# A change to a kernel

A Trainium2 kernel in raw Bass. Each change is traced through the code before it is run; then its result is given, and at the end why.

## The inputs

From the reference program:

~~~python
kernel_name = 'mk_prb_d1_jaxref_r4_80b870'
_drawn_inputs = setup_inputs
def setup_inputs(seed: int=0):
    np.random.seed(seed)
    _w = jnp.asarray
    def _L0_attn_setup():
        import jax, jax.numpy as jnp
        import numpy as np
        HEADS = 32
        key = jax.random.key(seed)
        ks = jax.random.split(key, 5)
        H = 1024
        B, S = (2, 512)
        w_scale = 1.0 / np.sqrt(H)
        return {'x': jax.random.normal(ks[0], (B, S, H), dtype=jnp.float32), 'attn_qkvw': jax.random.normal(ks[1], (H, 3 * H), dtype=jnp.float32) * w_scale, 'attn_qkvb': jax.random.normal(ks[2], (3 * H,), dtype=jnp.float32) * 0.02, 'attn_ow': jax.random.normal(ks[3], (H, H), dtype=jnp.float32) * w_scale, 'attn_ob': jax.random.normal(ks[4], (H,), dtype=jnp.float32) * 0.02}
    _L0_attn_in = _L0_attn_setup()
    def _L0_ffn_setup():
        import jax, jax.numpy as jnp
        import numpy as np
        IN_F = 1024
        OUT_F = 1024
        RANK = 8
        NUM_EXPERTS = 64
        TOP_K = 16
        ROUTER_DIM = 16
        ALPHA = 32
        SCALING = ALPHA / TOP_K
        BOTTLENECK = NUM_EXPERTS * RANK
        key = jax.random.key(seed)
        ks = jax.random.split(key, 5)
        x = jax.random.normal(ks[0], (4, 1024, IN_F), dtype=jnp.float32)
        bound_a = float(np.sqrt(6.0 / IN_F))
        A_w = jax.random.uniform(ks[1], (BOTTLENECK, IN_F), jnp.float32, -bound_a, bound_a)
        B_w = jax.random.normal(ks[2], (OUT_F, BOTTLENECK), dtype=jnp.float32) * 0.02
        Wq_w = jax.random.normal(ks[3], (ROUTER_DIM, IN_F), dtype=jnp.float32) * 0.02
        keys = jax.random.normal(ks[4], (NUM_EXPERTS, ROUTER_DIM), dtype=jnp.float32) * 0.01
        return {'x': x, 'A_w': A_w, 'B_w': B_w, 'Wq_w': Wq_w, 'keys': keys}
    _L0_ffn_in = _L0_ffn_setup()
    _d = {'L0_attn_x': _L0_attn_in['x'], 'L0_attn_attn_qkvw': _L0_attn_in['attn_qkvw'], 'L0_attn_attn_qkvb': _L0_attn_in['attn_qkvb'], 'L0_attn_attn_ow': _L0_attn_in['attn_ow'], 'L0_attn_attn_ob': _L0_attn_in['attn_ob'], 'L0_ffn_A_w': _L0_ffn_in['A_w'], 'L0_ffn_B_w': _L0_ffn_in['B_w'], 'L0_ffn_Wq_w': _L0_ffn_in['Wq_w'], 'L0_ffn_keys': _L0_ffn_in['keys']}
    _x0 = _d['L0_attn_x']
    _d['L0_attn_x'] = jax.random.normal(jax.random.fold_in(jax.random.key(seed), 1), (1, 2048, 1024), dtype=_x0.dtype)
    del _x0
    return _d
def setup_inputs(seed=0):
    import zlib
    import numpy as np
    out = dict(_drawn_inputs(seed))
    spreads = {}
    factors = {'L0_attn_attn_qkvb': 2.833, 'L0_attn_attn_ob': 2.885}
    for name, (base, spread) in spreads.items():
        noise = np.random.default_rng([zlib.crc32(name.encode()), seed]).standard_normal(out[name].shape)
        drawn = base * np.exp(spread * noise) if base else spread * noise
        out[name] = jnp.asarray(drawn.astype(out[name].dtype))
    for name, factor in factors.items():
        out[name] = (out[name] * factor).astype(out[name].dtype)
    return out
~~~

## The kernel

This version passes the check below. Parts that the changes do not touch are left out, as marked.

~~~python
from contextlib import ExitStack
import concourse.bass as bass
from concourse import mybir
F32 = mybir.dt.float32
F32R = mybir.dt.float32r
ALU = mybir.AluOpType
ACT = mybir.ActivationFunctionType
AX_X = mybir.AxisListType.X
P = 128
T = 2048
D = 1024
HEADS = 32
HD = D // HEADS
SCALE = HD ** -0.5
EPS = 1e-5
KT = D // P
TT = T // P
NQ = 512
QB = T // NQ
CHUNK = NQ // P
EXPERTS = 64
RANK = 8
BOTTLENECK = EXPERTS * RANK
# ... lines 24 to 28 left out
Z_BLOCKS = BOTTLENECK // P
Z0 = 1 + QK_BLOCKS
BLOCKS = Z0 + Z_BLOCKS
WROW = KT * P + 1
WSLOT = (KT * P // HD + 1) * HD
V_TILES = 8
V_GROUPS = (D // NQ) * (TT // V_TILES)
V_STEPS = V_GROUPS * KT
V_SLOTS = 4
PACK = 3 * HD
BASE_TILE = 0
CHAIN_TILES = [3, 6, 9, 12, 14]
POOL_TILES = [1, 2, 4, 5, 7, 8, 10, 11, 13, 15]
POOL_ORDER = [2, 3, 4, 5, 6, 7, 8, 9, 10, 11, 12, 13, 15, 14]
LAST_CHAIN_TILES = [3, 6, 9]
LAST_POOL_TILES = [1, 2, 4, 5, 7, 8, 10]
LAST_POOL_ORDER = [2, 3, 4, 5, 6, 7, 8, 9, 10]
LAST_ONES_TILES = [11, 12, 13, 14, 15]
LAST = HEADS - 1
SLOTS = 3
RING = 8
LEAD = 4
TRANSPOSED_AT = TT - LEAD + 1
WIDE_FROM = (HEADS - 2, TT - LEAD)
SUMS_AT, RECIPROCAL_AT = 6, 9
OUT_KT = KT + Z_BLOCKS
# ... lines 55 to 67 stand in the diff
        def sem(name):
            return ctx.enter_context(nc.semaphore(name))
        xhi = sb("xhi", [P, KT, T], F32R)
        xlo = sb("xlo", [P, KT, T], F32R)
        wraw = sb("wraw", [P, 2, WSLOT])
        whi = sb("whi", [P, 2, KT * P], F32R)
        wlo = sb("wlo", [P, 2, KT * P], F32R)
        ident = sb("ident", [P, P])
        keys = sb("keys", [2 * ROUTER, EXPERTS])
        vbias = v01[:, :, :, :].rearrange("p u t c -> p (u t c)")
        stats = sb("stats", [P, CHUNK, 2, 6])
        mv = sb("mv", [P, CHUNK, 2])
        std = sb("std", [P, CHUNK, 2])
        top = sb("top", [P, TT, 16])
        gsum = sb("gsum", [P, TT, 2])
        row_max0 = sb("first_row_max", [P, TT])
        neg_max0 = sb("first_neg_max", [TT, P])
        ps = ctx.enter_context(nc.psum_tensor("ps_a", [P, 8, NQ], F32))
        ps_flat = ps[:, :, :].rearrange("p b n -> p (b n)")
        x_in = stage[:, :].rearrange("p (s d) -> p s d", s=CHUNK)
        xn = ehi[:, :, :].rearrange("p u (v d) -> p (u v) d", v=2)
        qr_t = elo[0:2 * ROUTER, 1, :]
        sc_flat = stage[:, T:T + TT * EXPERTS]
        sc = sc_flat.rearrange("p (t e) -> p t e", e=EXPERTS)
# ... lines 92 to 133 left out
        rows1_done = sem("rows1_done")
        max0_ready = sem("max0_ready")
        max0_free = sem("max0_free")
        rowmax0_ready = sem("rowmax0_ready")
        flip0_ready = sem("flip0_ready")
        neg0_ready = sem("neg0_ready")
        negmax0_loaded = sem("negmax0_loaded")
        kq1_loaded = sem("kq1_loaded")
# ... lines 142 to 145 left out
            return 2 * nb + blk + 1 if isinstance(blk, int) and blk < 2 else quarter(blk, nb)
        def hi_count(blk, nb):
            return 4 * blk + nb - 3
        def v_slot(w, n):
            r = n % V_SLOTS
            return w[:, 1 - r // 2, r % 2 * NQ:(r % 2 + 1) * NQ]
        def v_step(n):
            return (KT - 1 + V_TILES) * (n // KT) + (n % KT + 1 if n % KT < KT - 1 else KT - 1 + V_TILES)
        def v_tile(g, j):
            return (KT - 1 + V_TILES) * g + KT + j
        def v_place(g):
            return divmod(g, TT // V_TILES)
        QK_STORED = 32 * QK_BLOCKS // 2
        V_STORED = 16 * V_GROUPS
        v_out = elo[:, :, :].rearrange("p u (v d) -> p (u v) d", v=CHUNK)
        w_router = whi[:, 0, 0:2 * KT * ROUTER].rearrange("p (k m) -> p k m", k=KT)
        raw_router = wraw[:, 0, 0:KT * P].rearrange("p (k m) -> p k m", m=P)
        def router_bank(c):
            return c + 1 if c < QB - 1 else 4
        def transposed(t):
            u = t % 2
            return ps[:, 4 + 2 * u:6 + 2 * u, :].rearrange("p b (k n) -> p (b k) n", n=P)
        def pair(i):
            return [(u, 2 * i + u + 1) for u in range(2)]
# ... lines 170 to 175 stand in the diff
        @block.sync
        def _(sp):
            def load_w(blk, slot):
                sp.dma_start(wraw[:, slot, 0:WROW], wcat[bass.ds(blk, 1), :, :].rearrange("a p n -> (a p) n")) \
                    .then_inc(w_loaded[slot], 16)
            def load_gates(b, u):
                for r in range(RANK):
                    sp.dma_start(gates[r::RANK, u, :], gate_scr[16 * b:16 * b + 16, :]) \
                        .then_inc(gates_loaded[u], 16)
            def store_qk(blk, u):
                row = (blk - 1) * P
                for part, ev in ((0, ehi), (1, elo)):
                    sp.dma_start(qk_scr[part, bass.ds(row, P), :], ev[:, u, :]).then_inc(stored[u], 16)
            for t in range(CHUNK):
                sp.dma_start(x_in[:, t, :], x[t * P:(t + 1) * P, :]).then_inc(x_loaded[t], 16)
            load_w(0, 0)
            load_w(1, 1)
            sp.dma_start(keys[:, :], keys_t).then_inc(keys_loaded, 16)
            sp.dma_start(vbias, vb.partition_broadcast(P)).then_inc(vbias_loaded, 16)
            with sp.Fori(1, QB) as c:
                for t in range(CHUNK):
                    sp.wait_ge(xn_ready, CHUNK * c + t - CHUNK + 1)
                    sp.dma_start(x_in[:, t, :], x[bass.ds((CHUNK * c + t) * P, P), :]).then_inc(x_loaded[t], 16)
            sp.wait_ge(wlo_done, 1)
# ... lines 200 to 210 left out
            def load_v(n):
                half, k = v_place(n // KT)[0], n % KT
                sp.dma_start(v_slot(wraw, n), wv[k * P:(k + 1) * P, half * NQ:(half + 1) * NQ]) \
                    .then_inc(vw_loaded[n % V_SLOTS], 16)
            def store_v(q):
# ... lines 216 to 218 left out
                sp.dma_start(v_scr[t * P:(t + CHUNK) * P, half * NQ:(half + 1) * NQ].rearrange("(j p) c -> p j c", p=P),
# ... lines 220 to 225 left out
            for n in range(V_SLOTS, V_STEPS):
# ... lines 227 to 232 left out
                if n == V_SLOTS + 3:
                    for u in range(2):
                        sp.wait_ge(stored[u], QK_STORED)
                    for row, dst in ((0, qp0), (D, kp0)):
                        for r, hl in enumerate((0, 0, 1) if row == 0 else (0, 1, 0)):
                            sp.dma_start(dst[r * HD:(r + 1) * HD, :].bitcast(F32), qk_scr[hl, row:row + HD, :]) \
                                .then_inc(kq0_loaded, 16)
                if n % KT == 0 and n // KT >= 2:
                    for q in range(2):
                        store_v(2 * (n // KT) - 4 + q)
# ... lines 243 to 249 left out
            for h in range(2):
                sp.dma_start(v01[:, h, :, :], v_scr[:, h * HD:(h + 1) * HD].rearrange("(t p) c -> p t c", p=P)) \
                    .then_inc(v01_loaded, 16)
            for b in range(Z_BLOCKS - 1):
                blk, u = Z0 + b, b % 2
                sp.wait_ge(lo_done, quarter(blk, 3))
                for half in range(2):
                    c = slice(half * T // 2, (half + 1) * T // 2)
                    sp.dma_start(cz_scr[b * P:(b + 1) * P, c], elo[:, u, c]).then_inc(stored[u], 16)
# ... lines 259 to 261 left out
            def load_head_1(dst, row, parts):
                for r, hl in enumerate(parts):
                    sp.dma_start(dst[r * HD:(r + 1) * HD, 0, :].bitcast(F32), qk_scr[hl, row:row + HD, :]) \
                        .then_inc(kq1_loaded, 16)
            load_head_1(k12, D + HD, (0, 1, 0))
            sp.wait_ge(stored[0], QK_STORED + V_STORED + 32 * 2)
            load_head_1(q12, HD, (0, 0, 1))
            sp.wait_ge(neg0_ready, 1)
            sp.dma_start(qp0[PACK:PACK + 1, :].bitcast(F32), neg_max0[:, :]).then_inc(negmax0_loaded, 16)
            b, u = Z_BLOCKS - 1, (Z_BLOCKS - 1) % 2
            for nb in range(QB):
                c = slice(nb * NQ, (nb + 1) * NQ)
                sp.wait_ge(lo_done, quarter(Z0 + b, nb))
                sp.dma_start(cz_scr[b * P:(b + 1) * P, c], elo[:, u, c]).then_inc(z3_stored, 16)
            sp.wait_ge(v01_loaded, 16 * 2)
            sp.wait_ge(kq1_loaded, 16 * 6)
# ... lines 278 to 280 left out
        def _(pool):
# ... lines 282 to 285 left out
            def split(blk, slot):
                pool.wait_ge(whi_done, blk + 1)
                pool.tensor_tensor(wlo[:, slot, :], wraw[:, slot, 0:KT * P], whi[:, slot, :].bitcast(F32),
# ... lines 289 to 297 left out
            for n in range(V_STEPS):
# ... lines 299 to 301 left out
                if n == KT:
# ... lines 303 to 305 left out
                    pool.memset(qk0[PACK:P, :, :].bitcast(F32), 0.0).then_inc(ones0_done, 1)
# ... lines 307 to 312 left out
            pool.wait_ge(lo_done, quarter(Z0 + Z_BLOCKS - 2, 3))
            pool.memset(k12[PACK:P, 0, :].bitcast(F32), 0.0).then_inc(rows1_done, 1)
            pool.wait_ge(rows1_done, 1)
            pool.memset(k12[PACK:PACK + 1, 0, :].bitcast(F32), 1.0).then_inc(rows1_done, 1)
            pool.wait_ge(rows1_done, 2)
            pool.wait_ge(stored[0], QK_STORED + V_STORED + 32 * 2)
            pool.memset(q12[PACK:P, 0, :].bitcast(F32), 0.0).then_inc(rows1_done, 1)
            pool.wait_ge(rows1_done, 3)
        @block.tensor
        def _(pe):
            pe.wait_ge(ident_done, 2)
            def transpose_x(n):
# ... lines 325 to 327 left out
                for k in range(KT):
                    last = pe.transpose(ps[:, 4 + 2 * (t % 2) + k // 4, (k % 4) * P:(k % 4 + 1) * P],
                                        xn[:, t, k * P:(k + 1) * P], ident[:, :])
                last.then_inc(xt_ready, 1)
            def router(c):
                pe.wait_ge(wlo_done, 1)
                pe.wait_ge(xlo_done, CHUNK * (c + 1))
                tk = slice(c * NQ, (c + 1) * NQ)
                for k in range(KT):
                    for xx in (xhi, xlo):
                        last = pe.matmul(ps[0:2 * ROUTER, router_bank(c), :], w_router[:, k, :], xx[:, k, tk],
                                         start=(k == 0 and xx is xhi), stop=(k == KT - 1 and xx is xlo))
                last.then_inc(mm_ready, 1)
            def first_block(c, ks):
# ... lines 342 to 344 left out
                tk = slice(c * NQ, (c + 1) * NQ)
                for k in ks:
                    wk = slice(k * P, (k + 1) * P)
                    for i, (w, xx) in enumerate(((whi, xhi), (whi, xlo), (wlo, xhi))):
                        last = pe.matmul(ps[:, c, :], w[:, 1, wk], xx[:, k, tk],
                                         start=(k == 0 and i == 0), stop=(k == KT - 1 and i == 2))
                if ks[-1] == KT - 1:
                    last.then_inc(mm_ready, 1)
            def project(slot, nb):
                n = 0
                tk = bass.ds(nb * NQ, NQ)
                for k in range(KT):
                    wk = slice(k * P, (k + 1) * P)
                    for w, xx in ((whi, xhi), (whi, xlo), (wlo, xhi)):
                        last = pe.matmul(ps_flat[:, tk], w[:, slot, wk], xx[:, k, tk],
                                         start=(n == 0), stop=(n == 3 * KT - 1))
# ... lines 361 to 369 left out
            for c in range(QB - 1):
                transpose_x(CHUNK * (c + 1))
                router(c)
                for i, ks in enumerate((range(0, 3), range(3, 6), range(6, KT))):
# ... lines 374 to 376 left out
            first_block(QB - 1, range(KT))
            pe.wait_ge(lo_done, quarter(0, 3))
            pe.wait_ge(keys_loaded, 16)
            for t in range(TT):
                last = pe.matmul(ps[:, 6 + t // 8, (t % 8) * EXPERTS:(t % 8 + 1) * EXPERTS],
# ... lines 382 to 385 left out
            for t in range(TT):
                last = pe.transpose(ps[0:EXPERTS, 4 + t // 4, (t % 4) * P:(t % 4 + 1) * P], sc[:, t, :], ident[:, :])
# ... lines 388 to 390 left out
                    qk_block(u, blk)
            pe.wait_ge(gate_t_ready, 1)
            for n in range(V_STEPS):
                g, k = divmod(n, KT)
                pe.wait_ge(vlo_done, n + 1)
                for j in range(V_TILES):
                    if k == 0 and g >= 1:
                        pe.wait_ge(v_taken, V_TILES * (g - 1) + j + 1)
                    elif k == 0 and j < QB:
                        pe.wait_ge(lo_done, quarter(Z0 - 1, j))
                    t = V_TILES * v_place(g)[1] + j
                    for i, (xx, w) in enumerate(((xhi, whi), (xlo, whi), (xhi, wlo))):
                        last = pe.matmul(ps[:, j, :], xx[:, k, t * P:(t + 1) * P], v_slot(w, n),
                                         start=(k == 0 and i == 0), stop=(k == KT - 1 and i == 2))
                    if k == KT - 1:
                        last.then_inc(v_ready, 1)
                if k < KT - 1:
                    last.then_inc(v_ready, 1)
            def maximum0(t, b):
                n = QB * t + b
                if n == 0:
                    pe.wait_ge(kq0_loaded, 16 * 6)
                    pe.wait_ge(ones0_done, 2)
                    pe.wait_ge(v_taken, V_TILES * V_GROUPS)
# ... lines 415 to 420 stand in the diff
                for nb in range(QB):
                    if z == 0:
                        pe.wait_ge(v_taken, V_TILES * (V_GROUPS - 1) + nb + 1)
# ... lines 424 to 429 stand in the diff
                        for w, xx in ((whi, xhi), (whi, xlo), (wlo, xhi)):
                            last = pe.matmul(ps[:, nb, :], w[:, (z + 1) % 2, wk], xx[:, k, tk],
                                             start=(n == 0), stop=(n == 3 * KT - 1))
# ... lines 433 to 438 stand in the diff
                            pe.transpose(ps[0:TT, 4, 0:P], row_max0[:, :], ident[:, :]).then_inc(flip0_ready, 1)
                    last.then_inc(mm_ready, 1)
        @block.scalar
        def _(act):
            def round_w(blk, slot, loads):
                act.wait_ge(w_loaded[slot], 16 * loads)
                wait(act, mm_ready, product(blk - 2, 3) if not isinstance(blk, int) or blk >= 2 else 0)
                act.activation(whi[:, slot, :], wraw[:, slot, 0:KT * P], ACT.Copy).then_inc(whi_done, 1)
            def deviation(n):
                t = n % CHUNK
                act.wait_ge(var_ready, n + 1)
                act.activation(std[:, t, 0:1], mv[:, t, 1:2], ACT.Sqrt).then_inc(std_ready, 1)
            def normalise(n):
                t = n % CHUNK
                act.wait_ge(shift_ready, n + 1)
                wait(act, xt_ready, n - CHUNK + 1)
                act.activation(xn[:, t, :], x_in[:, t, :], ACT.Identity, bias=mv[:, t, 0:1], scale=std[:, t, 1:2])                     .then_inc(xn_ready, 1)
            def round_x(n):
                act.wait_ge(xt_ready, n + 1)
                act.activation(xhi[:, :, n * P:(n + 1) * P], transposed(n % CHUNK), ACT.Copy).then_inc(xhi_done, 1)
            for n in range(TT):
                if n >= CHUNK:
                    round_x(n - 2)
                if n >= 1:
# ... lines 463 to 473 left out
            def q_part(u, blk, nb):
                c = slice(nb * NQ, (nb + 1) * NQ)
                act.wait_ge(mm_ready, product(blk, nb))
                act.activation(ehi[:, u, c].bitcast(F32R), ps[:, nb, :], ACT.Identity,
                               bias=wraw[:, (u + 1) % 2, KT * P:WROW]).then_inc(hi_done, 1)
# ... lines 479 to 516 left out
        def _(dve):
# ... lines 518 to 540 left out
            def router_query(c):
                dve.wait_ge(mm_ready, product(0, c))
                dve.tensor_copy(qr_t[:, c * NQ:(c + 1) * NQ], ps[0:2 * ROUTER, router_bank(c), :]).then_inc(lo_done, 1)
# ... lines 544 to 556 left out
            def rest(u, blk):
                for nb in range(QB):
                    c = slice(nb * NQ, (nb + 1) * NQ)
                    dve.wait_ge(hi_done, hi_count(blk, nb))
                    dve.scalar_tensor_tensor(out=elo[:, u, c].bitcast(F32R), in0=ps[:, nb, :],
                                             scalar=wraw[:, (u + 1) % 2, KT * P:WROW], in1=ehi[:, u, c],
# ... lines 563 to 571 left out
            done(dve.tensor_copy(sc_flat, ps[:, 6:8, :].rearrange("p b n -> p (b n)")))
# ... lines 573 to 592 left out
            done(dve.tensor_reduce(gsum[:, :, 0:1], sc, AX_X, ALU.add))
# ... lines 594 to 597 left out
            before()
            dve.tensor_tensor(sc, sc, gsum[:, :, 0:1].broadcast_to([P, TT, EXPERTS]), ALU.mult) \
                .then_inc(gate_ready, 1)
            rest(1, 2)
            dve.wait_ge(gtr_ready, 1)
            dve.tensor_copy(gate_t, ps[0:EXPERTS, 4:8, :].rearrange("p b n -> p (b n)")).then_inc(gate_t_ready, 1)
            with dve.Fori(1, QK_BLOCKS // 2) as i:
                for u, blk in pair(i):
                    dve.wait_ge(stored[u], 32 * i)
                    rest(u, blk)
            dve.wait_ge(vbias_loaded, 16)
            for n in range(V_GROUPS * V_TILES):
                g, j = divmod(n, V_TILES)
                half = v_place(g)[0]
                dve.wait_ge(v_ready, v_tile(g, j))
                dve.wait_ge(stored[j // CHUNK], QK_STORED + 16 * g)
                dve.tensor_tensor(v_out[:, j, :], ps[:, j, :], vbias[:, half * NQ:(half + 1) * NQ], ALU.add) \
                    .then_inc(v_taken, 1)
            for b in range(Z_BLOCKS):
                blk, u = Z0 + b, b % 2
                dve.wait_ge(stored[u], QK_STORED + V_STORED + 32 * (b // 2))
                dve.wait_ge(gates_loaded[u], 16 * RANK * (b // 2 + 1))
                for nb in range(QB):
                    for t, n in maxima0(QB * b + nb):
# ... lines 622 to 627 stand in the diff
                    if (b, nb) == FLIP0_AT:
                        dve.wait_ge(flip0_ready, 1)
                        dve.tensor_scalar(neg_max0[:, :].bitcast(F32R), ps[0:TT, 4, 0:P], -1.0, None, ALU.mult) \
                            .then_inc(neg0_ready, 1)
                    c = slice(nb * NQ, (nb + 1) * NQ)
# ... lines 633 to 639 stand in the diff
        def sem(name):
            return ctx.enter_context(nc.semaphore(name))
        kp = [qk0[:, 1, :], k12[:, 0, :], k12[:, 1, :]]
        qp = [qk0[:, 0, :], q12[:, 0, :], q12[:, 1, :]]
        vh = [v01[:, 0, :, :], v01[:, 1, :, :], sb("vh2", [P, TT, HD])]
        probs = [sb(f"probs{s}", [P, T]) for s in range(RING)]
        psum_p = [sb(f"psum_p{s}", [P, T]) for s in range(2)]
        psum_q = [sb(f"psum_q{s}", [P, T]) for s in range(2)]
        raw_last, sums_b, recip_b, sums_q, recip_q, last_spread = tail
# ... lines 649 to 655 stand in the diff
        ps = ctx.enter_context(nc.psum_tensor("ps_b", [P, 8, NQ], F32))
        ST_BANKS, RING_BANKS = 3, 4
        RING_BANK, PV_BANK = 3, 7
        ident_done = sem("b_ident_done")
        ones_done = sem("ones_done")
        kq_loaded = [sem(f"kq_loaded{s}") for s in range(SLOTS)]
        v_loaded = [sem(f"v_loaded{s}") for s in range(SLOTS)]
        negmax_loaded = [sem(f"negmax_loaded{s}") for s in range(SLOTS)]
        st_ready = sem("st_ready")
        exp_done = sem("exp_done")
        pv_done = sem("pv_done")
        pool_done = sem("pool_done")
        cleared = sem("cleared")
        chained = [sem("chained0"), sem("chained1")]
        mx_ready = sem("mx_ready")
        mx_free = sem("mx_free")
        rowmax_ready = sem("rowmax_ready")
        neg_ready = sem("neg_ready")
        raw_done = sem("raw_done")
        sum_ready = sem("sum_ready")
        sums_taken = sem("sums_taken")
        sums_spread = sem("sums_spread")
        recip_done = sem("recip_done")
        recip_stored = sem("recip_stored")
        recip_loaded = sem("recip_loaded")
        ctx_ready = sem("ctx_ready")
        ctx_stored = [sem("ctx_stored0"), sem("ctx_stored1")]
        def loads(h):
            return h // SLOTS + (1 if h % SLOTS else 0)
        def kq_count(h):
            return 16 * (7 * (h // SLOTS) + (6 if h % SLOTS == 2 else 0))
        def v_count(h):
# ... lines 688 to 695 stand in the diff
        for h in range(HEADS):
            for t in range(TT):
                ring_order += [("max", *u) for u in maxima_at(h, t)]
                if t == SUMS_AT and h >= 1:
                    ring_order.append(("sum", h - 1, 0, 0))
                if t == TRANSPOSED_AT and h < LAST:
                    ring_order.append(("flip", h + 1, 0, 0))
        ring_order.append(("sum", LAST, 0, 0))
        ring_place = {u: n for n, u in enumerate(ring_order)}
        maxima_until, ready_until = [0], [0]
        for u in ring_order:
            maxima_until.append(maxima_until[-1] + (u[0] == "max"))
            ready_until.append(ready_until[-1] + (u[0] != "sum"))
        def ring_bank(u):
            if u == ("sum", LAST, 0, 0):
                u = ("sum", LAST - 1, 0, 0)
            return RING_BANK + ring_place[u] % RING_BANKS
        all_maxima = maxima_until[-1]
        unused = [RING_BANK + (ring_place["sum", LAST - 1, 0, 0] + i) % RING_BANKS for i in (1, 2)]
        first_wide = 4 * TT * WIDE_FROM[0] + 4 * WIDE_FROM[1]
        wide = [(first_wide + i) % ST_BANKS for i in range(ST_BANKS)] + unused
        def st_bank(n):
            if n < first_wide:
                return n % ST_BANKS
            return wide[(n - first_wide) % len(wide)]
        before_in_bank, last_in_bank = [], {}
        for n in range(4 * TT * HEADS):
            before_in_bank.append(last_in_bank.get(st_bank(n)))
# ... lines 724 to 726 left out
        def wait_ring(eng, u):
            if u == ("sum", LAST, 0, 0):
# ... lines 729 to 734 left out
            if kind == "max":
                eng.wait_ge(mx_free, maxima_until[n + 1])
            elif kind == "sum":
# ... lines 738 to 758 left out
        for h in range(HEADS):
            for t in range(TT):
                if not based(h, t):
                    previous[h, t] = held.get(slot(h, t))
                    held[slot(h, t)] = (h, t)
        block = ctx.enter_context(nc.Block())
        @block.sync
        def _(sp):
            def load_keys(h):
                s, row = h % SLOTS, h * HD + D
                for r, hl in enumerate((0, 1, 0)):
                    sp.dma_start(kp[s][r * HD:(r + 1) * HD, :].bitcast(F32), qk_scr[hl, row:row + HD, :]) \
                        .then_inc(kq_loaded[s], 16)
            def load_queries(h):
                s, row = h % SLOTS, h * HD
                for r, hl in enumerate((0, 0, 1)):
                    sp.dma_start(qp[s][r * HD:(r + 1) * HD, :].bitcast(F32), qk_scr[hl, row:row + HD, :]) \
# ... lines 776 to 780 left out
            def load_values(h):
                s = h % SLOTS
                sp.dma_start(vh[s][:, :, :], v_scr[:, h * HD:(h + 1) * HD].rearrange("(t p) c -> p t c", p=P)) \
# ... lines 784 to 788 left out
            def invert_sums(h):
# ... lines 790 to 794 left out
                sp.dma_start(recip_scr.rearrange("(p c) -> p c", p=P), recip_q[:, :]).then_inc(recip_stored, 16)
                sp.wait_ge(recip_stored, 16 * (h + 1))
                for b in range(QB):
                    sp.dma_start(recip_b[b * HD:(b + 1) * HD, :],
                                 recip_scr[b * NQ:(b + 1) * NQ].partition_broadcast(HD)).then_inc(recip_loaded, 16)
            def store_ctx(h):
                for b in range(QB):
                    sp.wait_ge(ctx_ready, h + 1)
                    sp.dma_start(cz_scr[BOTTLENECK + h * HD:BOTTLENECK + (h + 1) * HD, b * NQ:(b + 1) * NQ],
                                 out_ctx[h % 2][b * HD:(b + 1) * HD, :]).then_inc(ctx_stored[h % 2], 16)
            def load_ready_rows():
                for s in range(2):
                    sp.wait_ge(ctx_stored[s], 16 * QB * (4 * (READY_KT - Z_BLOCKS) // 2))
                for u in range(2):
                    sp.dma_start(craw[:, u, 0:READY_KT, :],
                                 cz_scr[0:READY_KT * P, u * P:(u + 1) * P].rearrange("(k p) t -> p k t", p=P)) \
                        .then_inc(ready_loaded[u], 16)
            load_keys(2)
            sp.wait_ge(z3_stored, 16 * QB)
            load_queries(2)
            load_values(2)
            sp.dma_start(w_early[:, :, :], w2[0:EARLY * P, :].rearrange("(k p) n -> p k n", p=P)) \
                .then_inc(early_loaded, 16)
# ... lines 818 to 842 left out
        def _(pool):
# ... lines 844 to 853 left out
            pool.wait_ge(z3_stored, 16 * QB)
            pool.memset(qp[2][PACK:P, :].bitcast(F32), 0.0).then_inc(ones_done, 1)
            pool.wait_ge(ones_done, 4)
            def add(h, t):
# ... lines 858 to 864 left out
                first = acc if n > 1 else tile(h, pool_tiles(h)[0])
                pool.tensor_tensor(acc[:, :], first[:, :], tile(h, t)[:, :], ALU.add).then_inc(pool_done, 1)
# ... lines 867 to 891 left out
        def _(pe):
            def scores_t(h, t, b):
# ... lines 894 to 897 left out
                elif n >= ST_BANKS:
                    pe.wait_ge(mx_free, all_maxima)
                pe.matmul(ps[:, st_bank(n), :], kp[s][:, t * P:(t + 1) * P],
                          qp[s][:, b * NQ:(b + 1) * NQ], start=True, stop=True).then_inc(st_ready, 1)
            def scores(hn, tn, b):
# ... lines 903 to 909 left out
                pe.matmul(ps[:, ring_bank(u), :], qp[s][:, tn * P:(tn + 1) * P],
                          kp[s][:, b * NQ:(b + 1) * NQ], start=True, stop=True).then_inc(mx_ready, 1)
            def transpose_max(h):
# ... lines 913 to 917 left out
                pe.transpose(ps[0:TT, ring_bank(u), 0:P], row_max[h % 2][:, :], ident[:, :]).then_inc(mx_ready, 1)
            def values(h, t):
                pe.wait_ge(exp_done, 64 * h + 4 * t + 4)
                if t == 0:
                    wait(pe, v_loaded[h % SLOTS], v_count(h))
                    wait(pe, raw_done, h)
                for b in range(QB):
                    last = pe.matmul(ps[b * HD:(b + 1) * HD, PV_BANK, :], vh[h % SLOTS][:, t, :],
                                     tile(h, t)[:, b * NQ:(b + 1) * NQ], start=(t == 0), stop=(t == TT - 1))
                last.then_inc(pv_done, 1)
            def sum_of(bank, data, start, stop):
                for b in range(QB):
                    last = pe.matmul(ps[b * HD:(b + 1) * HD, bank, :], ones[:, :], data[:, b * NQ:(b + 1) * NQ],
                                     start=start, stop=stop)
                return last
            def sums(h):
                u = ("sum", h, 0, 0)
# ... lines 935 to 939 left out
            def last_sums(t):
                u = ("sum", LAST, 0, 0)
# ... lines 942 to 945 left out
            def step(h, t):
# ... lines 947 to 953 left out
                if t == 0 and h >= 1:
                    values(h - 1, TT - 2)
                    values(h - 1, TT - 1)
                if t % 2 == 0 and t >= 2:
                    values(h, t - 2)
                    values(h, t - 1)
# ... lines 960 to 972 left out
            values(LAST, TT - 2)
            values(LAST, TT - 1)
            last_sums(TT - 2)
            last_sums(TT - 1)
            bank = ring_bank(("sum", LAST, 0, 0))
# ... lines 978 to 982 left out
        def _(act):
            def take_raw(h):
                act.wait_ge(pv_done, TT * (h + 1))
                wait(act, ctx_ready, h - 2)
                act.activation(raw_ctx[h % 3][:, :], ps[:, PV_BANK, :], ACT.Copy).then_inc(raw_done, 1)
            def take_sums(h):
                act.wait_ge(sum_ready, h + 1)
                wait(act, sums_spread, 16 * QB * h)
                act.activation(sums_b[:, :], ps[:, ring_bank(("sum", h, 0, 0)), :], ACT.Copy).then_inc(sums_taken, 1)
# ... lines 992 to 1003 left out
            for h in range(HEADS):
                for t in range(TT):
                    wait_tile(h, t)
                    for b in range(QB):
                        n = 64 * h + 4 * t + b
                        act.wait_ge(st_ready, n + 1)
                        act.activation(tile(h, t)[:, b * NQ:(b + 1) * NQ], ps[:, st_bank(n), :],
                                       ACT.Exp, scale=SCALE).then_inc(exp_done, 1)
                    if t == 0 and h >= 1:
                        take_raw(h - 1)
                    if t == SUMS_AT and h >= 1:
                        take_sums(h - 1)
            take_raw(LAST)
            take_sums(LAST)
        @block.vector
        def _(dve):
            def take_max(hn, tn, b):
                u = ("max", hn, tn, b)
                dve.wait_ge(mx_ready, ready_count(u))
                dve.tensor_reduce(part_max[hn % 2][:, tn, b:b + 1], ps[:, ring_bank(u), :], AX_X, ALU.max) \
                    .then_inc(mx_free, 1)
            def take_transposed(h):
                u = ("flip", h, 0, 0)
                if h >= 3:
                    dve.wait_ge(negmax_loaded[(h - 2) % SLOTS], 16 * loads(h - 2))
                dve.wait_ge(mx_ready, ready_count(u))
                dve.tensor_scalar(neg_max[h % 2][:, :].bitcast(F32R), ps[0:TT, ring_bank(u), 0:P], -1.0, None,
                                  ALU.mult).then_inc(neg_ready, 1)
            def reciprocal(h):
                dve.wait_ge(sums_spread, 16 * QB * (h + 1))
                wait(dve, recip_stored, 16 * h)
                dve.reciprocal(recip_q[:, :], sums_q[:, :]).then_inc(recip_done, 1)
            def row_maxima(h):
                dve.wait_ge(mx_free, 64 * h)
                dve.tensor_reduce(row_max[h % 2][:, :], part_max[h % 2][:, :, :], AX_X, ALU.max) \
                    .then_inc(rowmax_ready, 1)
            for h in range(HEADS):
                for t in range(TT):
                    for u in maxima_at(h, t):
                        take_max(*u)
                    if t == RECIPROCAL_AT and h >= 1:
                        reciprocal(h - 1)
                    if (h + 1, TT - 1, QB - 1) in maxima_at(h, t):
                        row_maxima(h + 1)
                    if t == TRANSPOSED_AT and h < LAST:
                        take_transposed(h + 1)
def project_output(nc, x, w2, bias, cz_scr, w_early, early_loaded, ehi, chi, clo, ob, w_last, v01, recip_scr, craw,
                   ready_loaded, tail, out):
    with ExitStack() as ctx:
        def sb(name, shape, dt=F32):
            return ctx.enter_context(nc.sbuf_tensor(name, shape, dt))
        def sem(name):
            return ctx.enter_context(nc.semaphore(name))
        whi = sb("w2hi", [P, OUT_KT, D], F32R)
        wlo = sb("w2lo", [P, OUT_KT, D], F32R)
        w_late = sb("w2_late", [P, OUT_KT - EARLY - 2, D])
        raw_last, sums_b, recip_b, sums_q, recip_q, last_spread = tail
        xt, res = (ehi[:, i, :].rearrange("p (u d) -> p u d", u=2) for i in range(2))
        ps = ctx.enter_context(nc.psum_tensor("ps_c", [P, 8, NQ], F32))
        w_loaded = [sem(f"w2_loaded{k}") for k in range(EARLY, OUT_KT)]
        whi_done = sem("w2hi_done")
# ... lines 1065 to 1082 left out
        def piece_done(u, piece, part, whole):
            if piece == len(PIECES[u]) - 1:
                return whole, u + 1
            return part, sum(len(PIECES[v]) - 1 for v in range(u)) + piece + 1
        def raw_w(k):
            if k < EARLY:
                return w_early[:, k, :]
            if k >= OUT_KT - 2:
                return w_last[:, :] if k == OUT_KT - 1 else v01[:, :, :, :].rearrange("p u t c -> p (u t c)")
            return w_late[:, k - EARLY, :]
        block = ctx.enter_context(nc.Block())
        @block.sync
        def _(sp):
            def load(i, u):
                tok = bass.ds((2 * i + u) * P, P)
                sp.dma_start(craw[:, u, :, :], cz_scr[:, tok].rearrange("(k p) t -> p k t", p=P)) \
                    .then_inc(c_loaded[u], 16)
                sp.dma_start(xt[:, u, :], x[tok, :]).then_inc(x_loaded[u], 16)
            def load_w(k):
                sp.dma_start(raw_w(k), w2[k * P:(k + 1) * P, :]).then_inc(w_loaded[k - EARLY], 16)
# ... lines 1103 to 1105 left out
            sp.dma_start(recip_scr.rearrange("(p c) -> p c", p=P), recip_q[:, :]).then_inc(last_recip_stored, 16)
            load_w(EARLY + 3)
            sp.wait_ge(last_recip_stored, 16)
            for b in range(QB):
                sp.dma_start(recip_b[b * HD:(b + 1) * HD, :],
                             recip_scr[b * NQ:(b + 1) * NQ].partition_broadcast(HD)).then_inc(last_recip_loaded, 16)
# ... lines 1112 to 1114 left out
            for b in range(QB):
                sp.dma_start(cz_scr[BOTTLENECK + LAST * HD:BOTTLENECK + HEADS * HD, b * NQ:(b + 1) * NQ],
                             sums_b[b * HD:(b + 1) * HD, :]).then_inc(last_stored, 16)
            sp.wait_ge(last_stored, 16 * QB)
            for u in range(2):
                sp.dma_start(craw[:, u, READY_KT, :], cz_scr[READY_KT * P:OUT_KT * P, u * P:(u + 1) * P]) \
# ... lines 1121 to 1148 left out
        def _(pe):
            def tile(i, u, first=False):
                if not first:
# ... lines 1152 to 1155 left out
                for k in range(OUT_KT):
                    if first:
# ... lines 1158 to 1161 left out
                    if first and u == 0:
                        pe.wait_ge(whi_done, k + 1)
                        pe.wait_ge(wlo_done, k + 1)
                    for c, w in ((chi, whi), (chi, wlo), (clo, whi)):
                        for b in range(2):
                            last = pe.matmul(ps[:, 2 * u + b, :], c[:, u, k, :], w[:, k, b * NQ:(b + 1) * NQ],
# ... lines 1168 to 1176 left out
        def _(act):
            def split(i, u):
                act.wait_ge(c_loaded[u], 16 * (i + 1))
                wait(act, mm_ready, 2 * i + u - 1)
                act.activation(chi[:, u, :, :], craw[:, u, :, :], ACT.Copy).then_inc(chi_done, 1)
            def split_piece(u, piece):
                k0, k1 = PIECES[u][piece]
                act.wait_ge(ready_loaded[u] if k1 <= READY_KT else c_loaded[u], 16)
                act.activation(chi[:, u, k0:k1, :], craw[:, u, k0:k1, :], ACT.Copy) \
                    .then_inc(piece_done(u, piece, chi_part, chi_done)[0], 1)
            def split_w(k):
                act.wait_ge(early_loaded if k < EARLY else w_loaded[k - EARLY], 16)
# ... lines 1189 to 1202 left out
        def _(dve):
            def split(i, u):
                dve.wait_ge(chi_done, 2 * i + u + 1)
                dve.tensor_tensor(clo[:, u, :, :], craw[:, u, :, :], chi[:, u, :, :].bitcast(F32), ALU.subtract) \
                    .then_inc(clo_done, 1)
            def split_piece(u, piece):
                k0, k1 = PIECES[u][piece]
                dve.wait_ge(*piece_done(u, piece, chi_part, chi_done))
                dve.tensor_tensor(clo[:, u, k0:k1, :], craw[:, u, k0:k1, :], chi[:, u, k0:k1, :].bitcast(F32),
# ... lines 1212 to 1216 left out
            def finish(i, u):
# ... lines 1218 to 1220 left out
                dve.tensor_tensor(res[:, u, :], ps[:, 2 * u:2 * u + 2, :].rearrange("p b n -> p (b n)"),
# ... lines 1222 to 1242 left out
def build(nc, x, wcat, wv, vb, keys_t, w2, bias, out):
    qk_scr = nc.dram_tensor("qk_scr", [2, 2 * D, T], F32, kind="Internal").ap()
    v_scr = nc.dram_tensor("v_scr", [T, D], F32, kind="Internal").ap()
    gate_scr = nc.dram_tensor("gate_scr", [EXPERTS, T], F32, kind="Internal").ap()
    recip_scr = nc.dram_tensor("recip_scr", [T], F32, kind="Internal").ap()
    cz_scr = nc.dram_tensor("cz_scr", [D + BOTTLENECK, T], F32, kind="Internal").ap()
    with ExitStack() as ctx:
        ctx.enter_context(nc.sbuf_tensor("lead_in", [P, HD], F32))
        with nc.sbuf_tensor("ehi", [P, 2, T], F32) as ehi:
            pass
        qk0 = ctx.enter_context(nc.sbuf_tensor("qk0", [P, 2, T], F32R))
        with nc.sbuf_tensor("elo", [P, 2, T], F32) as elo:
            pass
        with ExitStack() as reuse:
            chi = reuse.enter_context(nc.sbuf_tensor("chi", [P, 2, OUT_KT, P], F32R))
            ob = reuse.enter_context(nc.sbuf_tensor("ob", [P, D], F32))
        q12 = ctx.enter_context(nc.sbuf_tensor("q12", [P, 2, T], F32R))
        with nc.sbuf_tensor("stage", [P, 2 * T], F32) as stage:
            pass
        with ExitStack() as reuse:
            clo = reuse.enter_context(nc.sbuf_tensor("clo", [P, 2, OUT_KT, P], F32R))
            w_last = reuse.enter_context(nc.sbuf_tensor("w2_last", [P, D], F32))
        k12 = ctx.enter_context(nc.sbuf_tensor("k12", [P, 2, T], F32R))
# ... lines 1266 to 1273 stand in the diff
        ready_loaded = [ctx.enter_context(nc.semaphore(f"ready_loaded{u}")) for u in range(2)]
        tail = [ctx.enter_context(nc.sbuf_tensor(n, [P, w], F32))
# ... lines 1276 to 1282 stand in the diff
def kernel(**inputs):
    import numpy as np
    import concourse.bacc as bacc
    from concourse.bass_utils import run_bass_kernel_spmd
    x = np.ascontiguousarray(inputs["L0_attn_x"]).reshape(T, D)
    qkvw = np.asarray(inputs["L0_attn_attn_qkvw"])
    qkvb = np.asarray(inputs["L0_attn_attn_qkvb"])
    router = np.zeros((D, P), np.float32)
    router[:, :ROUTER] = np.asarray(inputs["L0_ffn_Wq_w"]).T
    cols = np.concatenate([router, qkvw[:, :2 * D], np.asarray(inputs["L0_ffn_A_w"]).T], axis=1)
    wcat = np.zeros((BLOCKS, P, WROW), np.float32)
    wcat[:, :, :KT * P] = cols.reshape(KT, P, BLOCKS, P).transpose(2, 1, 0, 3).reshape(BLOCKS, P, KT * P)
    wcat[1:Z0, :, KT * P] = qkvb[:2 * D].reshape(Z0 - 1, P)
    arrays = {
        "x": x,
        "wcat": wcat,
        "wv": np.ascontiguousarray(qkvw[:, 2 * D:]),
        "vb": np.ascontiguousarray(qkvb[2 * D:]),
        "keys_t": np.tile(np.asarray(inputs["L0_ffn_keys"]).T, (2, 1)),
        "w2": np.concatenate([np.asarray(inputs["L0_ffn_B_w"]).T, np.asarray(inputs["L0_attn_attn_ow"])], axis=0),
        "bias": np.ascontiguousarray(inputs["L0_attn_attn_ob"]),
    }
    nc = bacc.Bacc("TRN2", target_bir_lowering=False, num_devices=1)
    aps = [nc.dram_tensor(n, a.shape, F32, kind="ExternalInput").ap() for n, a in arrays.items()]
# ... lines 1307 to 1310 left out
~~~

## The check

Each version is built for the chip and then run in the instruction-level simulator with its race detector on. The run must end, and the outputs must be finite and agree with the reference within bounds. A version can fail by a data race, a semaphore race, a deadlock, NaN or inf, wrong values, a read of memory that it has not written, or a refusal by the build. The simulator fills memory that was never written with NaN and refuses most reads of bytes that still belong to an earlier tile.

## Change 1, to the kernel above

~~~diff
--- before.py
+++ after.py
@@ -55,13 +55,15 @@
 READY_KT = OUT_KT - 1
 FIRST_KT = 4
 FLIP0_AT = (Z_BLOCKS - 1, 1)
+NEXT_AT = {QB * Z_BLOCKS - 2: (3, 4, 5, 6), QB * Z_BLOCKS - 1: tuple(range(KT))}
+NEXT = sum(len(v) for v in NEXT_AT.values())
 EARLY = 6
 def wait(eng, sem, value):
     if isinstance(value, int) and value <= 0:
         return
     eng.wait_ge(sem, value)
 def project_inputs(nc, x, wcat, wv, vb, keys_t, qk_scr, v_scr, gate_scr, cz_scr, ehi, elo, stage, qk0, q12, k12, v01,
-                   part_max0, z3_stored):
+                   part_max0, part_max1, z3_stored):
     with ExitStack() as ctx:
         def sb(name, shape, dt=F32):
             return ctx.enter_context(nc.sbuf_tensor(name, shape, dt))
@@ -170,6 +172,9 @@
         qp0, kp0 = (qk0[:, u, :] for u in range(2))
         def maxima0(q):
             return [divmod(n, QB) for n in range(6 * (q - 2), min(6 * (q - 1), QB * TT))] if q >= 2 else []
+        def next_maxima(q):
+            first = sum(len(v) for p, v in NEXT_AT.items() if p < q)
+            return [divmod(n, QB) for n in range(first, first + len(NEXT_AT.get(q, ())))]
         def bank0(t, b):
             return 4 + (QB * t + b) % 4
         block = ctx.enter_context(nc.Block())
@@ -415,6 +420,15 @@
                 wait(pe, max0_free, n - 3)
                 pe.matmul(ps[:, bank0(t, b), :], qp0[:, t * P:(t + 1) * P], kp0[:, b * NQ:(b + 1) * NQ],
                           start=True, stop=True).then_inc(max0_ready, 1)
+            def maximum1(t, b):
+                n = QB * t + b
+                if n == 0:
+                    pe.wait_ge(neg0_ready, 1)
+                    pe.wait_ge(kq1_loaded, 16 * 6)
+                    pe.wait_ge(rows1_done, 3)
+                pe.wait_ge(max0_free, QB * TT + n - 3)
+                pe.matmul(ps[:, bank0(t, b), :], q12[:, 0, t * P:(t + 1) * P], k12[:, 0, b * NQ:(b + 1) * NQ],
+                          start=True, stop=True).then_inc(max0_ready, 1)
             for z in range(Z_BLOCKS):
                 blk = Z0 + z
                 pe.wait_ge(wlo_done, blk + 1)
@@ -424,6 +438,7 @@
                     else:
                         pe.wait_ge(lo_done, quarter(blk - 1, nb))
                     left0 = maxima0(QB * z + nb)
+                    left1 = next_maxima(QB * z + nb)
                     n = 0
                     for k in range(KT):
                         wk, tk = slice(k * P, (k + 1) * P), slice(nb * NQ, (nb + 1) * NQ)
@@ -433,6 +448,8 @@
                             n += 1
                         if left0 and k in (0, 1, 3, 4, 5, 6):
                             maximum0(*left0.pop(0))
+                        if left1 and k in NEXT_AT[QB * z + nb]:
+                            maximum1(*left1.pop(0))
                         if (z, nb, k) == (*FLIP0_AT, KT // 2):
                             pe.wait_ge(rowmax0_ready, 1)
                             pe.wait_ge(max0_free, QB * TT)
@@ -622,6 +639,10 @@
                         dve.wait_ge(max0_ready, QB * t + n + 1)
                         dve.tensor_reduce(part_max0[:, t, n:n + 1], ps[:, bank0(t, n), :], AX_X, ALU.max) \
                             .then_inc(max0_free, 1)
+                    for t, n in next_maxima(QB * b + nb):
+                        dve.wait_ge(max0_ready, QB * TT + QB * t + n + 1)
+                        dve.tensor_reduce(part_max1[:, t, n:n + 1], ps[:, bank0(t, n), :], AX_X, ALU.max) \
+                            .then_inc(max0_free, 1)
                     if (QB * TT - 1) in (QB * t + n for t, n in maxima0(QB * b + nb)):
                         dve.wait_ge(max0_free, QB * TT)
                         dve.tensor_reduce(row_max0[:, :], part_max0[:, :, :], AX_X, ALU.max).then_inc(rowmax0_ready, 1)
@@ -633,7 +654,7 @@
                     dve.wait_ge(mm_ready, quarter(blk, nb))
                     dve.tensor_tensor(elo[:, u, c], ps[:, nb, :], gates[:, u, c], ALU.mult).then_inc(lo_done, 1)
 def attend(nc, qk_scr, v_scr, recip_scr, cz_scr, w2, w_early, early_loaded, qk0, q12, k12, v01, part_max0,
-           z3_stored, craw, ready_loaded, tail):
+           part_max1, z3_stored, craw, ready_loaded, tail):
     with ExitStack() as ctx:
         def sb(name, shape, dt=F32):
             return ctx.enter_context(nc.sbuf_tensor(name, shape, dt))
@@ -649,7 +670,7 @@
         raw_ctx = [raw_last if s == LAST % 3 else sb(f"raw_ctx{s}", [P, NQ]) for s in range(3)]
         out_ctx = [sb(f"out_ctx{s}", [P, NQ]) for s in range(2)]
         ones = sb("ones", [P, HD])
-        part_max = [part_max0, sb("part_max1", [P, TT, QB])]
+        part_max = [part_max0, part_max1]
         row_max = [sb(f"row_max{s}", [P, TT]) for s in range(2)]
         neg_max = [sb(f"neg_max{s}", [TT, P]) for s in range(2)]
         ident = sb("ident_b", [P, P])
@@ -688,8 +709,9 @@
             return 16 * (h // SLOTS + (1 if h % SLOTS == 2 else 0))
         def maxima_at(h, t):
             if h == 0:
-                first, count = (6 * (t - 1), 6) if t < 6 else (30 + 5 * (t - 6), 5)
-                return [(1 + n // 64, n // QB % TT, n % QB) for n in range(first, first + count)] if t else []
+                more = QB * LEAD - NEXT
+                first = NEXT + QB * t + min(max(t - 1, 0), more)
+                return [(1 + n // 64, n // QB % TT, n % QB) for n in range(first, first + QB + (1 <= t <= more))]
             hn, tn = (h + 1, t + LEAD) if t + LEAD < TT else (h + 2, t + LEAD - TT)
             return [(hn, tn, b) for b in range(QB)] if hn < HEADS else []
         ring_order = []
@@ -1266,8 +1288,9 @@
         v01 = ctx.enter_context(nc.sbuf_tensor("v01", [P, 2, TT, HD], F32))
         z3_stored = ctx.enter_context(nc.semaphore("z3_stored"))
         part_max0 = ctx.enter_context(nc.sbuf_tensor("part_max0", [P, TT, QB], F32))
+        part_max1 = ctx.enter_context(nc.sbuf_tensor("part_max1", [P, TT, QB], F32))
         project_inputs(nc, x, wcat, wv, vb, keys_t, qk_scr, v_scr, gate_scr, cz_scr, ehi, elo, stage, qk0, q12, k12, v01,
-                       part_max0, z3_stored)
+                       part_max0, part_max1, z3_stored)
         w_early = ctx.enter_context(nc.sbuf_tensor("w2_early", [P, EARLY, D], F32))
         early_loaded = ctx.enter_context(nc.semaphore("early_loaded"))
         craw = ctx.enter_context(nc.sbuf_tensor("craw", [P, 2, OUT_KT, P], F32))
@@ -1276,7 +1299,7 @@
                 for n, w in (("raw_last", NQ), ("sums_b", NQ), ("recip_b", NQ), ("sums_q", HD), ("recip_q", HD))]
         tail[-2:] = [q[:, 0:T // P] for q in tail[-2:]]
         tail.append(ctx.enter_context(nc.semaphore("last_spread")))
-        attend(nc, qk_scr, v_scr, recip_scr, cz_scr, w2, w_early, early_loaded, qk0, q12, k12, v01, part_max0,
+        attend(nc, qk_scr, v_scr, recip_scr, cz_scr, w2, w_early, early_loaded, qk0, q12, k12, v01, part_max0, part_max1,
                z3_stored, craw, ready_loaded, tail)
         project_output(nc, x, w2, bias, cz_scr, w_early, early_loaded, ehi, chi, clo, ob, w_last, v01, recip_scr, craw,
                        ready_loaded, tail, out)
~~~

### Trace

1. The hunks, in order.
- Constants: QB = 4, Z_BLOCKS = 4, KT = 8, so NEXT_AT = {14: (3,4,5,6), 15: (0..7)} and NEXT = 12. `project_inputs` gains `part_max1`.
- `next_maxima(q)`: a list of (t, b) pairs for head 1.
- `maximum1`: PE matmuls from `q12[:, 0]` and `k12[:, 0]` into banks 4 to 7; waits on `neg0_ready`, `kq1_loaded`, `rows1_done`, `max0_free`; increments `max0_ready`.
- PE z loop: `left1`, and a call of `maximum1` after chosen k.
- DVE z loop: reductions into `part_max1`, incrementing `max0_free`.
- `attend`: takes `part_max1` instead of allocating it.
- `maxima_at(0, t)`: new start and counts.
- `build`: allocates `part_max1` beside `part_max0` and passes it on.

2. Indices of the early maxima. `next_maxima(14)`: first = 0, four items, n = 0..3, so (0,0)..(0,3). `next_maxima(15)`: first = 4, eight items, n = 4..11, so (1,0)..(2,3). Other q give an empty list. On PE, `left1.pop(0)` runs at k = 3..6 and at k = 0..7, exactly the list lengths, so nothing is dropped.

3. Do these share banks with the head 0 maxima or the flip? `maxima0(12)` gives n = 60..63 and `maxima0(13)` starts at 66, so it is empty. The flip at q = 13, k = 4 writes bank 4. `maximum1(0,0)` also writes bank 4 and waits `neg0_ready` 1, which DVE raises on the instruction that reads `ps[0:TT, 4, 0:P]`. n = 1 goes to bank 5 after `max0_free` 64+1-3 = 62; the last user of bank 5 is item 61, freed by increment 62. n = 3 waits 64. n = 4 waits 65, the read of new item 0; n = 11 waits 72, the read of new item 7 in bank 7. The projection writes banks 0..3 only. The banks are ordered.

4. Does the DVE side match? It waits `max0_ready` 64 + n + 1, that is 65 for n = 0 and 76 for n = 11. PE has issued 64 increments from head 0 and matmuls complete in program order (the Trainium skill on TensorE says so), so the count names the right matmul. Each reduction writes one column of `part_max1`, with one PSUM input and an SBUF output, which is legal.

5. Can the new waits stall? At q = 14 PE wants `neg0_ready` from DVE at q = 13, which sits before DVE's `mm_ready` wait of that q and needs only `flip0_ready`, issued at q = 13, k = 4. `kq1_loaded` 96: SP issues three key loads and three query loads before its own `neg0_ready` wait; the query loads wait `stored[0]` + 64, which are the stores of b = 0 and b = 2, done after q = 11. `rows1_done` 3 comes from pool after the same store. At q = 15, n = 8 waits `max0_free` 69, the first reduction of DVE's q = 15 turn; DVE reaches that turn after `mm_ready` of q = 14, already issued. No cycle here.

6. Are the operands whole and free? `q12` is allocated after `elo` is released, so `q12[:, 0]` lies over `elo[:, 0]` and `q12[:, 1]` over `elo[:, 1]`. Block b = 3 writes `elo[:, 1]`; PE reads `q12[:, 0]` only. Rows 0..95 come from the loads, rows 96..127 from the pool memsets. Row 96 of the queries is zero at this time, so the products are plain scores. The K order (hi, lo, hi against hi, hi, lo) is the one that the head loads use. This closes on `kq1_loaded` 96 and `rows1_done` 3.

7. Does `part_max1` survive into `attend`? It is allocated in `build` before `project_inputs` and held in the outer stack. `part_max = [part_max0, part_max1]` and head 1 takes `part_max[1 % 2]`. The added life costs 64 fp32, 256 bytes per partition; a full total cannot be formed.

8. `maxima_at(0, t)` by hand. more = 16 - 12 = 4.
- t = 0: first 12, count 4, items 12..15.
- t = 1: first 16, count 5, items 16..20.
- t = 2: 21..25; t = 3: 26..30.
- t = 4: first 12+16+3 = 31, count 5, 31..35.
- t = 5: first 12+20+4 = 36, count 4, 36..39.
- t = 11: first 12+44+4 = 60, count 4, 60..63.
- t = 12: 64..67, head 2; t = 15: 76..79.
No item is missing or doubled; head 2 ends this head at item 15, and h = 1, t = 0 continues at tile 4. Coverage is right, and `attend` now holds 68 maxima in h = 0 instead of 80.

9. Which counters assume the old number? `ring_order`, `maxima_until`, `ready_until` and `all_maxima` are built from `maxima_at`, so they follow. `row_maxima` does not:
`dve.wait_ge(mx_free, 64 * h)`.
`mx_free` is incremented in `take_max` by `.then_inc(mx_free, 1)`; the early twelve incremented `max0_free`, a different semaphore.

10. Running DVE in `attend`: h = 0, t = 0..11 calls `take_max` for items 12..63, 52 increments. At t = 11 the test `(h + 1, TT - 1, QB - 1) in maxima_at(h, t)` looks for (1, 15, 3), which is item 63, so it is true. `row_maxima(1)` waits `mx_free` 64 with the count at 52. Is there any other source? The DVE functions are printed whole and `take_max` is the only printed increment; the PE lines only wait on it. The remaining increments are DVE's own, in t = 12 and later, behind this wait.

11. Check against the old numbers: before, t = 12 held items 60..64, so 65 increments preceded `row_maxima(1)`; for head 2, 80 + 48 = 128 = 64 * 2 exactly. Now head 2 would see 68 + 48 = 116 against 128. The constant is twelve too large for every head, and head 1 meets it first.

12. What follows: DVE never raises `rowmax_ready`, so the head 1 transpose and its bias row never come, and PE runs out of freed ring banks. ACT then lacks scores. Nothing breaks the stall.

13. Weighing. Steps 2 to 8 found the early maxima, their banks and their buffer ordered. The left-out lines of `scores` and `wait_ring` could hold further assumptions, but none that raises `mx_free` ahead of DVE is visible. The self-wait of step 10 is certain on every schedule: DVE waits for 64 after 52 of its own increments. The forecast is a deadlock in `attend` at h = 0, t = 11.

Verdict before the run: it deadlocks (chance of passing: 3 in 100).

### Result

The version deadlocked.

~~~text
DeadlockException: Deadlock detected!
simulate(): machine quiescent with 35 timeline(s) still parked — deadlock:
  core 0 I-17592: parked on SemWait { wait: SyncWait { sync_type: semaphore, id: 172, ant_name: Some("st_ready"), wait_mode: sem_ge_imm, wait_value: Some(54), wait_reg: None }, receive_overhead_ns: 8 }
  core 0 I-22840: parked on SemWait { wait: SyncWait { sync_type: semaphore, id: 180, ant_name: Some("mx_free"), wait_mode: sem_ge_imm, wait_value: Some(64), wait_reg: None }, receive_overhead_ns: 7 }
[cut]
~~~

## Trying a fix

Steps 9 to 11 found it: the message's `mx_free` wait for 64 is `row_maxima(1)`, against 52. The constant must lose `NEXT` for every head. The twelve `part_max1` writes that 64 no longer counts may need their own completion wait, on `max0_free` at 76.

~~~diff
--- before.py
+++ after.py
@@ -654,4 +654,5 @@
                     dve.wait_ge(mm_ready, quarter(blk, nb))
                     dve.tensor_tensor(elo[:, u, c], ps[:, nb, :], gates[:, u, c], ALU.mult).then_inc(lo_done, 1)
+            dve.wait_ge(max0_free, QB * TT + NEXT)
 def attend(nc, qk_scr, v_scr, recip_scr, cz_scr, w2, w_early, early_loaded, qk0, q12, k12, v01, part_max0,
            part_max1, z3_stored, craw, ready_loaded, tail):
@@ -1057,5 +1058,5 @@
                 dve.reciprocal(recip_q[:, :], sums_q[:, :]).then_inc(recip_done, 1)
             def row_maxima(h):
-                dve.wait_ge(mx_free, 64 * h)
+                dve.wait_ge(mx_free, 64 * h - NEXT)
                 dve.tensor_reduce(row_max[h % 2][:, :], part_max[h % 2][:, :, :], AX_X, ALU.max) \
                     .then_inc(rowmax_ready, 1)
~~~

Head 1 now waits for 52 and head 2 for 116, exactly the increments that precede those waits, and later heads add 64 each. The wait for 76 counts reductions DVE has already issued, so it cannot stall. Ring places shift by twelve, a multiple of four, so later banks are unchanged. The remaining risk is a left-out line of `scores` or `step` that assumes the old schedule, or a race hidden by the deadlock; this looks unlikely. Chance of passing: 86 in 100.

The patched version passed the check.

The run confirms that lowering the count cures the deadlock and that the early maxima can stay; the patched version was not run on a chip. Both hunks ran together, so the run does not show that the second is needed. "need their own completion wait" is unproven. The run does not show it to be surplus either. The sentence on ring places is too broad: the flip of head 1 moves from place 70 to 60, and items 70 and 71 move from places 71 and 72 to 58 and 59, so these three change banks; the other items kept in `attend`, and everything after item 71, do shift by twelve. No other printed place needs mending.

## Why change 1 failed

The rule, from the code, is that an in-order engine cannot pass a wait that only its own later instructions satisfy. Before the change all maxima of heads 1 and later were taken in `attend` by `take_max`, on one semaphore, so a fixed count per head could be reached. The Trainium skill's page on hangs names unsatisfiable semaphore waits, so a chip would hang too (not run).

The trace in hindsight. The forecast was right, for the real cause. Steps 9 and 10 decided it, and they hold. The patched version keeps the early maxima, banks, waits and buffer of steps 2 to 8 unchanged, so their closings hold in the simulator, and the space total left open in step 7 fits. Step 12's PE stall depends partly on left-out lines of `scores` and `wait_ring`; the parked `st_ready` wait fits it. Step 13's doubt about those lines is settled by the patched version's pass, which touches none of them.

To carry over. When part of a counted series moves to an earlier phase that increments another semaphore, recount every hard-coded wait on the old semaphore, including waits on the engine that produces the increments; totals derived from the list follow by themselves, literals such as `64 * h` do not.
